# A change to a kernel

A Trainium2 kernel in Tile for eight cores. Each change is traced through the code before it is run; then its result is given, and at the end why.

## The inputs

From the reference program:

~~~python
kernel_name = 'mk_perceiver_d1_seqx_r2_171e0f'
~~~

The reference program's inputs, by name, type and shape, before any split over the cores:

~~~text
x: bfloat16 [16, 64, 512]
ctx_1024: bfloat16 [16, 1601, 512]
L0_xattn_Wq: bfloat16 [512, 512]
L0_xattn_Wk: bfloat16 [512, 512]
L0_xattn_Wv: bfloat16 [512, 512]
L0_xattn_Wp: bfloat16 [512, 512]
L0_xattn_bp: bfloat16 [512]
L0_attn_Wq: bfloat16 [512, 512]
L0_attn_bq: bfloat16 [512]
L0_attn_Wk: bfloat16 [512, 512]
L0_attn_bk: bfloat16 [512]
L0_attn_Wv: bfloat16 [512, 512]
L0_attn_bv: bfloat16 [512]
L0_attn_Wo: bfloat16 [512, 512]
L0_attn_bo: bfloat16 [512]
L0_ffn_W_fc: bfloat16 [2048, 512]
L0_ffn_W_proj: bfloat16 [512, 2048]
~~~

## The kernel

This version passes the check below.

~~~python
from fractions import Fraction
import ml_dtypes
import numpy as np
import concourse.bass as bass
from concourse import mybir
from concourse.kernels.custom_comms.operand import DstId, remote_transfer
from concourse.libnrt import CoreAddress, get_dma_mask_from_physical, logical_to_physical_core_id
from concourse.masks import make_identity
B3 = ("core_a", "core_b", "hbm")
BF = mybir.dt.bfloat16
F32 = mybir.dt.float32
AF = mybir.ActivationFunctionType
OP = mybir.AluOpType
NH, HD, D, NQ, NK, NB = 16, 32, 512, 64, 1601, 2
FF = 2048
EPS = 1e-5
SC = HD ** -0.5
def input_shard_spec():
    return {"x": (B3, None, None), "ctx_1024": (B3, None, None)}
def lif_thresholds(beta=Fraction(9, 10), thr=Fraction(1), steps=5):
    pieces = [(None, None, Fraction(0), Fraction(0), 0)]
    for _ in range(steps):
        new = []
        for lo, hi, a, c, n in pieces:
            cuts = [lo]
            if a > 0:
                t = (thr - c) / a
                if (lo is None or t > lo) and (hi is None or t < hi):
                    cuts.append(t)
            cuts.append(hi)
            for l, h in zip(cuts, cuts[1:]):
                fired = (a > 0 and l is not None and a * l + c >= thr) or (a == 0 and c > thr)
                a2, c2 = beta * a + 1, beta * c - (thr if fired else 0)
                t = (thr - c2) / a2
                if (l is None or t > l) and (h is None or t < h):
                    new.append((l, t, a2, c2, n))
                    new.append((t, h, a2, c2, n + 1))
                else:
                    new.append((l, h, a2, c2, n + (l is not None and a2 * l + c2 >= thr)))
        pieces = new
    out = []
    for (_, h, _, _, n), (l, _, _, _, m) in zip(pieces, pieces[1:]):
        assert h == l and m >= n
        out += [float(h)] * (m - n)
    assert len(out) == steps and pieces[0][4] == 0
    return out
def tables():
    bf = ml_dtypes.bfloat16
    bias = -(2.0 ** np.linspace(-4.0, -0.3, NH))[:, None] * np.arange(NQ)[None, :]
    E = np.repeat(np.exp(bias).reshape(2, 2, 4, NQ).transpose(1, 3, 0, 2).reshape(128, 8)[:, :, None], HD, axis=2).astype(bf)
    ind = np.zeros((4, 128), bf)
    ali = np.zeros((4, 4, 2, NQ), bf)
    for half in range(2):
        a = np.stack([np.stack([bias[4 * (2 * gh + half) + r] for gh in range(2)]) for r in range(4)]) / SC
        hi = a.astype(bf)
        ali[half], ali[2 + half] = hi, (a - hi.astype(np.float64)).astype(bf)
        ind[half, half * 64:half * 64 + 64] = ind[2 + half, half * 64:half * 64 + 64] = 1
    sel = np.zeros((128, 2, NQ), bf)
    for r in range(4):
        for gh in range(2):
            sel[32 * r + gh, gh, :] = 1
    return {"E": E, "ind": ind, "ali": ali, "sel": sel}
def kernel(tc, ins, outs):
    nc = tc.nc
    PS = bass.MemoryType.PSUM
    x, ctx = ins["x"], ins["ctx_1024"]
    cf = ctx.rearrange("b s d -> (b s) d")
    xf = x.rearrange("b s d -> (b s) d")
    taus = lif_thresholds()
    consts = tables()
    with (
        tc.tile_pool(name="w", bufs=1) as wp,
        tc.tile_pool(name="work", bufs=1) as wk,
        tc.tile_pool(name="pt", bufs=3) as ptp,
        tc.tile_pool(name="pm", bufs=3, space=PS) as pm,
        tc.tile_pool(name="pa", bufs=1, space=PS) as pa,
    ):
        nc.scalar.preload_act_table_set("natural_log_exp_and_others")
        def wload(name, shape=(128, 4, 512)):
            return wp.tile(list(shape), BF, name=name)
        yT = wload("yT", (128, 4, NB * NK + 14))
        ytail = wload("ytail", (128, 4, 16))
        x_all = wload("x_all", (128, 512))
        x_row = wload("x_row", (64, 2, 512))
        Wk, Wv, Wq, Wp = (wload(n) for n in ("Wk", "Wv", "Wq", "Wp"))
        aq, ak, av, ao = (wload(n) for n in ("aqT", "akT", "avT", "aoT"))
        fc = wload("fcT", (128, 4, FF))
        pj = wload("pjT", (128, 16, 512))
        bpr, bor = wload("bpr", (64, 512)), wload("bor", (64, 512))
        bq, bk, bv = (wload(n, (128, 4)) for n in ("bq", "bk", "bv"))
        E, ind, ali, sel = (wload(n, c.shape) for n, c in consts.items())
        def natural(w):
            return w.rearrange("(k p) e -> p k e", p=128)
        def tr(out, in_):
            nc.sync.dma_start_transpose(out=out, in_=in_)
        def ytr(a, b):
            tr(yT[:, :, a:b], cf[a:b, :])
        nc.scalar.dma_start(out=Wk[:], in_=natural(ins["L0_xattn_Wk"]))
        ytr(0, 256)
        ytr(256, 512)
        nc.scalar.dma_start(out=x_all[:], in_=xf)
        nc.scalar.dma_start(out=Wv[:], in_=natural(ins["L0_xattn_Wv"]))
        ytr(512, 1024)
        nc.scalar.dma_start(out=Wq[:], in_=natural(ins["L0_xattn_Wq"]))
        for a, b in ((1024, 1616), (1616, 2128), (2128, 2640), (2640, 3200)):
            ytr(a, b)
        tr(ytail[:], cf[3186:3202, :])
        nc.gpsimd.tensor_copy(yT[:, :, 3200:3202], ytail[:, :, 14:16])
        nc.sync.dma_start(out=Wp[:], in_=natural(ins["L0_xattn_Wp"]))
        nc.sync.dma_start(out=x_row[:], in_=x.rearrange("b s d -> s b d"))
        nc.sync.dma_start(out=bpr[:], in_=ins["L0_xattn_bp"][:].partition_broadcast(64))
        nc.sync.dma_start(out=bor[:], in_=ins["L0_attn_bo"][:].partition_broadcast(64))
        for t, (n, c) in zip((E, ind, ali, sel), consts.items()):
            nc.sync.dma_start(out=t[:], in_=nc.inline_tensor(c, name="tbl_" + n)[:])
        with nc.allow_non_contiguous_dma(reason="small bias columns"):
            for t, n in ((bq, "bq"), (bk, "bk"), (bv, "bv")):
                nc.sync.dma_start(out=t[:], in_=ins["L0_attn_" + n].rearrange("(k p) -> p k", p=128))
        for t, n in ((aq, "Wq"), (ak, "Wk"), (av, "Wv"), (ao, "Wo")):
            tr(t[:], ins["L0_attn_" + n][:, :])
        for i in range(4):
            tr(fc[:, :, i * 512:(i + 1) * 512], ins["L0_ffn_W_fc"][i * 512:(i + 1) * 512, :])
        for i in range(4):
            tr(pj[:, i * 4:(i + 1) * 4, :], ins["L0_ffn_W_proj"][:, i * 512:(i + 1) * 512])
        ident = wload("ident", (128, 128))
        make_identity(nc, ident[:])
        ones = wload("ones", (128, 32))
        nc.gpsimd.memset(ones[:], 1.0)
        epsc = wp.tile([128, 1], F32, name="epsc")
        nc.gpsimd.memset(epsc[:], EPS)
        negm = wload("negm", (128, 4, 32))
        nc.gpsimd.memset(negm[:], 0.0)
        def mm(shape, dtype=F32, tag="mm"):
            return pm.tile(list(shape), dtype, tag=tag, name=tag)
        def wtile(shape, dtype, tag):
            return wk.tile(list(shape), dtype, tag=tag, name=tag)
        def rstd_of(mv, n):
            rs = wtile([n, 2], F32, "rs")
            nc.scalar.activation(rs[:, 0:1], mv[:, 1:2], AF.Ln, bias=epsc[:n, :])
            nc.scalar.activation(rs[:, 1:2], rs[:, 0:1], AF.Exp, scale=-0.5)
            return rs[:, 1:2]
        def ln_apply_T(X, mv, n, tag):
            rs = rstd_of(mv, n)
            xn = wtile([n, 512], BF, "xn" + tag)
            for c in range(2):
                cs = slice(c * 256, (c + 1) * 256)
                nc.vector.tensor_scalar(xn[:, cs], X[:, cs], mv[:, 0:1], rs, OP.subtract, OP.mult)
            tp = mm([128, 4, n], BF)
            for k in range(4):
                nc.tensor.transpose(tp[:, k, :], xn[:, k * 128:(k + 1) * 128], ident[:n, :n])
            xT = wtile([128, 4, n], BF, "xT" + tag)
            nc.vector.tensor_copy(xT[:], tp[:])
            return xT
        def recip(out, in_, tag):
            l = wtile([128, 256], F32, tag)
            nc.scalar.activation(l[:], in_, AF.Ln)
            nc.scalar.activation(out, l[:], AF.Exp, scale=-1.0)
        KT = wload("KT", (128, 4, NB * NK))
        V = wload("V", (128, 26, 512))
        QT = wload("QT", (128, 4, 128))
        res = wload("res", (128, 2, 256))
        def kproj(b, c):
            k0 = b * NK + c * 512
            k1 = min(k0 + 512, (b + 1) * NK)
            for g in range(4):
                p = mm([128, 512])
                for k in range(4):
                    nc.tensor.matmul(p[:, :k1 - k0], lhsT=Wk[:, k, g * 128:(g + 1) * 128], rhs=yT[:, k, k0:k1], start=k == 0, stop=k == 3)
                (nc.scalar.copy if g == 3 else nc.vector.tensor_copy)(KT[:, g, k0:k1], p[:, :k1 - k0])
                yield
        def vproj(b, t):
            k0 = b * NK + t * 128
            n = min(128, (b + 1) * NK - k0)
            p = mm([128, 512])
            for k in range(4):
                nc.tensor.matmul(p[:n, :], lhsT=yT[:, k, k0:k0 + n], rhs=Wv[:, k, :], start=k == 0, stop=k == 3)
            (nc.scalar.copy if t % 2 else nc.vector.tensor_copy)(V[:n, b * 13 + t, :], p[:n, :])
        def scores(b, ts):
            sc = pa.tile([128, 4, 512], F32, tag="sc", name="sc")
            for i, t in enumerate(ts):
                k0 = b * NK + t * 128
                n = min(128, (b + 1) * NK - k0)
                for g in range(4):
                    for r in range(4):
                        nc.tensor.matmul(sc[:n, r, i * 256 + g * 64:i * 256 + g * 64 + 64], lhsT=KT[r * 32:(r + 1) * 32, g, k0:k0 + n],
                                         rhs=QT[r * 32:(r + 1) * 32, g, b * 64:(b + 1) * 64], start=True, stop=True, tile_position=(r * 32, 0))
            n = min(128, NK - ts[0] * 128)
            pt = ptp.tile([128, 4, 512], BF, tag="pt", name="pt")
            w = 256 * len(ts)
            nc.scalar.activation(pt[:n, :, :w], sc[:n, :, :w], AF.Exp, scale=SC)
            if len(ts) == 1:
                return pt, pt
            ps = ptp.tile([128, 4, 256], BF, tag="ps", name="ps")
            nc.vector.tensor_add(ps[:], pt[:, :, 0:256], pt[:, :, 256:512])
            return pt, ps
        def pv(b, ts, pts, acc):
            pt, ps = pts
            for i, t in enumerate(ts):
                n = min(128, NK - t * 128)
                last = t == 12
                for g in range(4):
                    for r in range(4):
                        h = 4 * g + r
                        nc.tensor.matmul(acc[r * 32:(r + 1) * 32, g * 64:(g + 1) * 64], lhsT=V[:n, b * 13 + t, h * 32:(h + 1) * 32],
                                         rhs=pt[:n, r, i * 256 + g * 64:i * 256 + (g + 1) * 64], start=False, stop=last,
                                         tile_position=(0, r * 32), skip_group_check=True)
            for r in range(4):
                nc.tensor.matmul(acc[r * 32:(r + 1) * 32, 256:512], lhsT=ones[:n, :], rhs=ps[:n, r, 0:256],
                                 start=False, stop=last, tile_position=(0, r * 32), skip_group_check=True)
        accs = {}
        def xattn(b):
            accs[b] = acc = pa.tile([128, 512], F32, tag="acc", name="acc")
            nc.vector.memset(acc[:], 0.0)
            pend = None
            for c in range(7):
                ts = [2 * c, 2 * c + 1] if c < 6 else [12]
                if c % 2 == 0:
                    yield from kproj(b, c // 2)
                for t in ts:
                    vproj(b, t)
                    yield
                if c == 0 and b == 0:
                    prologue()
                pt = scores(b, ts)
                if pend:
                    pv(b, *pend, acc)
                yield
                pend = (ts, pt)
            pv(b, *pend, acc)
            yield
        xb = wp.tile([64, 2, 512], F32, name="xb")
        bo2 = wp.tile([64, 512], F32, name="bo2")
        bvr = wload("bvr", (128, 4, 64))
        def prologue():
            st = wtile([128, 6], F32, "st")
            nc.vector.bn_stats(st[:], x_all[:])
            mv = wtile([128, 2], F32, "mv")
            nc.vector.bn_aggr(mv[:], st[:])
            xT = ln_apply_T(x_all, mv, 128, "a")
            p = mm([128, 4, 128])
            for g in range(4):
                for k in range(4):
                    nc.tensor.matmul(p[:, g, :], lhsT=Wq[:, k, g * 128:(g + 1) * 128], rhs=xT[:, k, :], start=k == 0, stop=k == 3)
            nc.vector.tensor_copy(QT[:], p[:])
        def side():
            nc.gpsimd.tensor_add(xb[:], x_row[:], bpr[:].unsqueeze(1).to_broadcast([64, 2, 512]))
            nc.gpsimd.tensor_copy(bvr[:], bv[:].unsqueeze(2).to_broadcast([128, 4, 64]))
            p = mm([64, 512])
            for k in range(4):
                nc.tensor.matmul(p[:], lhsT=bvr[:, k, :], rhs=ao[:, k, :], start=k == 0, stop=k == 3)
            nc.vector.tensor_add(bo2[:], p[:], bor[:])
        def out_proj(aT, W, add, tag):
            X = wtile([64, 512], F32, tag)
            st = wtile([64, 2, 6], F32, "st2")
            for c in range(2):
                cs = slice(c * 256, (c + 1) * 256)
                p = mm([64, 256])
                for g in range(4):
                    nc.tensor.matmul(p[:], lhsT=aT[:, g, :], rhs=W[:, g, cs], start=g == 0, stop=g == 3)
                nc.vector.tensor_add(X[:, cs], p[:], add[:, cs])
                nc.vector.bn_stats(st[:, c, :], X[:, cs])
            mv = wtile([64, 2], F32, "mv2")
            nc.vector.bn_aggr(mv[:], st[:].rearrange("p a b -> p (a b)"))
            return X, mv
        def v4(ap):
            return ap.rearrange("p (g q) -> p g q", g=4)
        def tail(b):
            acc = accs[b]
            aT = wtile([128, 4, 64], BF, "aT")
            rec = wtile([128, 256], F32, "rec")
            recip(rec[:], acc[:, 256:512], "lns")
            nc.vector.tensor_tensor(aT[:], v4(acc[:, 0:256]), v4(rec[:]), OP.mult)
            yield
            x1, mv = out_proj(aT, Wp, xb[:, b, :], "x1")
            x1b = wtile([64, 512], F32, "x1b")
            nc.gpsimd.tensor_add(x1b[:], x1[:], bo2[:])
            yield
            n1 = ln_apply_T(x1, mv, 64, "b")
            yield
            qk = []
            for w, bias, nm in ((aq, bq, "q2"), (ak, bk, "k2")):
                p = mm([128, 4, 64])
                for g in range(4):
                    for k in range(4):
                        nc.tensor.matmul(p[:, g, :], lhsT=w[:, k, g * 128:(g + 1) * 128], rhs=n1[:, k, :], start=k == 0, stop=k == 3)
                t = wtile([128, 4, 64], BF, nm)
                nc.vector.tensor_tensor(t[:], p[:], bias[:].unsqueeze(2).to_broadcast([128, 4, 64]), OP.add)
                qk.append(t)
            yield
            sq = pa.tile([128, 4, 512], F32, tag="sc", name="sc")
            for r in range(4):
                nc.tensor.matmul(sq[:, r, 0:128], lhsT=ind[:], rhs=ali[:, r, :, :], start=True, stop=False, skip_group_check=True)
            for g in range(4):
                for r in range(4):
                    h0 = (g % 2) * 64
                    nc.tensor.matmul(sq[h0:h0 + 64, r, (g // 2) * 64:(g // 2) * 64 + 64], lhsT=qk[0][r * 32:(r + 1) * 32, g, :], rhs=qk[1][r * 32:(r + 1) * 32, g, :],
                                     start=False, stop=True, tile_position=(r * 32, h0), skip_group_check=True)
            nc.vector.tensor_reduce(negm[:, :, 0:2], sq[:, :, 0:128].rearrange("p r (c k) -> p r c k", c=2), mybir.AxisListType.X, OP.max, negate=True)
            p = mm([128, 256])
            for k in range(4):
                for b2 in range(2):
                    nc.tensor.matmul(p[b2 * 64:(b2 + 1) * 64, :], lhsT=n1[:, k, :], rhs=av[:, k, :].rearrange("p (a b e) -> p b a e", a=2, b=2)[:, b2],
                                     start=k == 0, stop=k == 3, tile_position=(0, b2 * 64), skip_group_check=True)
            v2 = wtile([128, 8, HD], BF, "v2")
            nc.vector.tensor_tensor(v2[:], p[:].rearrange("p (h d) -> p h d", h=8), E[:], OP.mult)
            yield
            mp = mm([128, 128], BF)
            nc.tensor.transpose(mp[:], negm[:].rearrange("p r c -> p (r c)"), ident[:])
            mT = wtile([128, 128], BF, "mT")
            nc.vector.tensor_copy(mT[:], mp[:])
            sc = pa.tile([128, 4, 512], F32, tag="sc", name="sc")
            hs = [(a, b2, r) for a in range(2) for b2 in range(2) for r in range(4)]
            for a, b2, r in hs:
                nc.tensor.matmul(sc[b2 * 64:(b2 + 1) * 64, r, a * 64:(a + 1) * 64], lhsT=qk[1][r * 32:(r + 1) * 32, 2 * a + b2, :], rhs=qk[0][r * 32:(r + 1) * 32, 2 * a + b2, :],
                                 start=a == 0, stop=False, tile_position=(r * 32, b2 * 64), skip_group_check=True)
            for a, b2, r in hs:
                nc.tensor.matmul(sc[b2 * 64:(b2 + 1) * 64, r, a * 64:(a + 1) * 64], lhsT=sel[r * 32:(r + 1) * 32, a, :], rhs=mT[r * 32:(r + 1) * 32, b2 * 64:(b2 + 1) * 64],
                                 start=False, stop=True, tile_position=(r * 32, b2 * 64), skip_group_check=True)
            p2 = wtile([128, 4, 128], BF, "p2")
            nc.scalar.activation(p2[:], sc[:, :, 0:128], AF.Exp, scale=SC)
            yield
            o = pa.tile([128, 4, 512], F32, tag="sc", name="sc")
            for bank, lhs in ((2, E), (0, v2)):
                for a, b2, r in hs:
                    nc.tensor.matmul(o[r * 32:(r + 1) * 32, bank + b2, a * 64:(a + 1) * 64], lhsT=lhs[b2 * 64:(b2 + 1) * 64, a * 4 + r, :], rhs=p2[b2 * 64:(b2 + 1) * 64, r, a * 64:(a + 1) * 64],
                                     start=True, stop=True, tile_position=(b2 * 64, r * 32), skip_group_check=True)
            oT = wtile([128, 4, 64], BF, "oT")
            rec = wtile([128, 2, 128], F32, "rec2")
            ln2 = wtile([128, 2, 128], F32, "ln2")
            nc.scalar.activation(ln2[:], o[:, 2:4, 0:128], AF.Ln)
            nc.scalar.activation(rec[:], ln2[:], AF.Exp, scale=-1.0)
            nc.vector.tensor_tensor(oT[:].rearrange("p (a b) q -> p b a q", a=2), o[:, 0:2, 0:128].rearrange("p b (a q) -> p b a q", a=2),
                                    rec[:].rearrange("p b (a q) -> p b a q", a=2), OP.mult)
            yield
            x2, mv = out_proj(oT, ao, x1b, "x2")
            yield
            n2 = ln_apply_T(x2, mv, 64, "c")
            x5 = wtile([128, 256], F32, "x5")
            for c in range(2):
                nc.scalar.mul(x5[c * 64:(c + 1) * 64, :], x2[:, c * 256:(c + 1) * 256], 5.0)
            yield
            hT = wtile([128, 16, 64], BF, "hT")
            for f4 in range(4):
                p = mm([128, 4, 64])
                for f in range(4):
                    ff = f4 * 4 + f
                    for k in range(4):
                        nc.tensor.matmul(p[:, f, :], lhsT=fc[:, k, ff * 128:(ff + 1) * 128], rhs=n2[:, k, :], start=k == 0, stop=k == 3)
                rl = wtile([128, 4, 64], F32, "rl")
                nc.scalar.activation(rl[:], p[:], AF.Relu)
                nc.vector.tensor_tensor(hT[:, f4 * 4:(f4 + 1) * 4, :], rl[:], p[:], OP.mult)
                yield
            ys = []
            for c in range(2):
                y = mm([128, 128])
                for f in range(16):
                    for hf in range(2):
                        c0 = hf * 256 + c * 128
                        nc.tensor.matmul(y[hf * 64:(hf + 1) * 64, :], lhsT=hT[:, f, :], rhs=pj[:, f, c0:c0 + 128], start=f == 0, stop=f == 15,
                                         tile_position=(0, hf * 64), skip_group_check=True)
                ys.append(y)
                if c == 0:
                    yield
            for tau in taus:
                for c, y in enumerate(ys):
                    xs = x5[:, c * 128:(c + 1) * 128]
                    nc.vector.scalar_tensor_tensor(xs, y[:], tau, xs, OP.is_gt, OP.add)
            for c in range(2):
                nc.vector.tensor_scalar(res[:, b, c * 128:(c + 1) * 128], x5[:, c * 128:(c + 1) * 128], 0.2, None, OP.mult)
            yield
        warm = wload("warm", (128, 512))
        nc.vector.memset(warm[:], 0.0)
        every = wload("every", (128, 8, 512))
        nc.gpsimd.memset(every[:], 0.0)
        of = outs[0].rearrange("(r b) s (h c) -> h s r b c", b=2, h=2)
        def send(cc, b):
            slot = cc.sems[b]
            cs = slice(b * 256, (b + 1) * 256)
            nc.gpsimd.tensor_copy(every[:, 0, cs], res[:, b, :])
            for arm in tc.SwitchCoreId([mybir.EngineType.Pool], n=128):
                rank = arm.logical % 8
                phys = [logical_to_physical_core_id(arm.logical - rank + r, arm.node_id_4) for r in range(8)]
                if rank == 0:
                    if b == 0:
                        cc.wait_entry_barrier(synchronizes=[every[:, 1:8, :]])
                    n = sum(get_dma_mask_from_physical(p, phys[0]).bit_count() for p in phys[1:])
                    cc.wait_inc(slot, n, acquire=[every[:, 1:8, cs]])
                else:
                    to = CoreAddress.from_physical(phys[0])
                    cc.remote_dma_fused([remote_transfer(
                        dst_ids=[DstId(rid=to.rid, pnc=to.pnc)], dma_engine_mask=get_dma_mask_from_physical(phys[rank], phys[0]),
                        remote_sem=slot.sem, src=res[:, b, :], dst=every[:, rank, cs])])
        def store(b):
            for h in range(2):
                nc.sync.dma_start(out=of[h, :, :, b, :], in_=every[h * 64:(h + 1) * 64, :, b * 256:(b + 1) * 256])
        PE = {mybir.EngineType.PE}
        with tc.manual_schedule(engines=PE):
            pw = mm([128, 512])
            for _ in range(8):
                nc.tensor.matmul(pw[:], lhsT=warm[:, 0:128], rhs=warm[:], start=True, stop=True)
            for _ in xattn(0):
                pass
            side()
            t0, t1 = tail(0), tail(1)
            for i, _ in enumerate(xattn(1)):
                if i >= 10 and i % 3 == 0:
                    next(t0, None)
            live = True
            while live:
                next(t1)
                live = next(t0, 0) != 0
        with tc.collective(replica_groups=[list(range(8))], shared_outs=[every[:, 1:8, :]], sems=2) as cc:
            send(cc, 0)
            with tc.manual_schedule(engines=PE):
                for _ in t1:
                    pass
            send(cc, 1)
        store(0)
        store(1)
~~~

## The check

Each version is built for the chip and then run in the instruction-level simulator with its race detector on. The run must end, and the outputs must be finite and agree with the reference within bounds. A version can fail by a data race, a semaphore race, a deadlock, NaN or inf, wrong values, a read of memory that it has not written, or a refusal by the build. The simulator fills memory that was never written with NaN and refuses most reads of bytes that still belong to an earlier tile. Tile gives a tile its slot at its first write; tiles of one tag take their slots in the order in which the code first writes them, while other ready work may be reordered; a deadlock over slots is found when the kernel is built.

## Change 1, to the kernel above

~~~diff
--- before.py
+++ after.py
@@ -375,11 +375,11 @@
         def send(cc, b):
             slot = cc.sems[b]
             cs = slice(b * 256, (b + 1) * 256)
-            nc.gpsimd.tensor_copy(every[:, 0, cs], res[:, b, :])
             for arm in tc.SwitchCoreId([mybir.EngineType.Pool], n=128):
                 rank = arm.logical % 8
                 phys = [logical_to_physical_core_id(arm.logical - rank + r, arm.node_id_4) for r in range(8)]
                 if rank == 0:
+                    nc.gpsimd.tensor_copy(every[:, 0, cs], res[:, b, :])
                     if b == 0:
                         cc.wait_entry_barrier(synchronizes=[every[:, 1:8, :]])
                     n = sum(get_dma_mask_from_physical(p, phys[0]).bit_count() for p in phys[1:])
@@ -402,7 +402,7 @@
             side()
             t0, t1 = tail(0), tail(1)
             for i, _ in enumerate(xattn(1)):
-                if i >= 10 and i % 3 == 0:
+                if i >= 22 and i % 3 == 0:
                     next(t0, None)
             live = True
             while live:
~~~

### Trace

1. Hunk one moves `nc.gpsimd.tensor_copy(every[:, 0, cs], res[:, b, :])` from before the switch into its `rank == 0` arm; it touches slot 0 of `every`, `res`, and the Pool queue. Hunk two raises `i >= 10` to `i >= 22`, moving `tail(0)` steps later; it touches PE order, the `work` tags (one slot each), and PSUM tags `mm` (3), `sc` and `acc` (1 each).

2. Who needs slot 0 of `every`? Only `store` reads it. On ranks 1 to 7 it now holds the zeros of `nc.gpsimd.memset(every[:], 0.0)`, so it is written and finite. Those ranks never receive slots 1 to 7 either, and before the change put their own batch in slot 0, so they held no full result even then. Rank 0 alone gathers, and still copies.

3. Is the moved copy legal and ordered? It is SBUF to SBUF on Pool, the switch's engine. Its input `res[:, b, :]` comes from the DVE multiply in the tail's last step, a dependence Tile tracks; the other arms already read `res` as a DMA source. The entry barrier and `wait_inc` name slots 1 to 7, disjoint from slot 0. The sync-queue store depends on the copy through the tile `every`. How the arms' semaphore counts are evened is not printed; the remote DMA also sits in only some arms.

4. Trip counts. `xattn(1)` yields 16 (kproj) + 13 (vproj) + 7 + 1 = 37, so i runs 0 to 36. Before, 12, 15, ..., 36 gave nine advances; now 24, 27, 30, 33, 36 give five. `tail` yields 15 times: s1 aT, s2 x1, s3 n1, s4 qk, s5 sq/v2, s6 p2, s7 oT, s8 x2, s9 n2/x5, s10–13 hT, s14 y0, s15 y1 and `res`. The loop then pairs t1 s1 with t0 s6, up to t1 s10 with t0 s15, then t1 s11 with t0's end. `next(t1)` never exhausts; four steps remain for the `for _ in t1`.

5. Does `acc` lock up? The memset of acc1 at i=0 needs acc0 released; acc0's readers are now emitted at i=24. `pv(1, ...)` first sits before the yield at i=9, so PE waits there. The readers are the ACT Ln into `lns` and the DVE multiply into `aT`, both fresh like `rec` between them, needing only `pv(0)`. ACT and DVE are not manually ordered, so they go ahead. No cycle.

6. Which tags now overlap between tails? `x1b`: t1 s2 writes it before t0 s8 reads the old one. The Pool add waits for t0 s8; PE between them runs t0 s7 and the t1 s3 transposes, which need `x1`, not `x1b`. The wait ends.

7. `x5`: t1 s9 writes it by ACT before t0 s15 finishes with the old one. t1 s9's transposes use `xnc`; t1 s10 uses `n2`. Neither needs x5, so t0 s15 is reached.

8. `hT`: t1 s10's DVE write waits until the y1 matmuls of t0 s15 have read the old hT, meanwhile holding its `mm` tile p. Slots in order: tp of t1 s9, y0, p, y1. Can y1 get one? tp is freed by the copy into `xTc`, whose old readers s10–13 lie earlier on PE. So y0, p and y1 occupy at most three slots. y1 completes, old hT is freed, p drains; the tau operations free y0 and y1 before t1 s11's p. `rl` is held by t1 s10 alone. This closes.

9. Remaining tags: `mv2` runs t1 s2, read t1 s3, then t0 s8, read t0 s9. `q2`, `k2`, `v2`, `p2` and `xTb` end in t0 before t1 starts them (v2: t0 s7 against t1 s5, which follows t0 s9). `negm` goes t0 s5, s6, then t1 s5. `sc` goes through t0 s5, s6, s7 before t1 s5, and follows the last scores.

10. PSUM bits: the Trainium skill's PSUM page has a starting matmul clear bits over its bank and quadrants. Each interleaved tile has its own bank, so no group's bits are cleared by the other tail.

11. Weighing: values are unchanged on rank 0, and every new slot wait resolves. The riskiest access is t1 s10's `hT` write, closed because y1 still gets an `mm` slot and can run. The arm-local copy leaves a small doubt. The forecast is a pass.

Verdict before the run: it passes the check (chance of passing: 83 in 100).

### Result

The version passed the check.

## Why change 1 passed

A near version deadlocked:

~~~text
concourse.bass_interp.DeadlockException: Deadlock detected!
Tile x5_2033 (needed by I-2034, InstActivation from kernel.py::339) is waiting for a slot of tag 'x5' (without tag= or offset=, a tile's tag is its name) of pool 'work' (bufs=1); all of that tag's slots are held by x5_1919.
Tile xTc_2031 (needed by I-2032, InstTensorCopy from kernel.py::151) is waiting for a slot of tag 'xTc' (without tag= or offset=, a tile's tag is its name) of pool 'work' (bufs=1); all of that tag's slots are held by xTc_1917.
If the tiles on a line above must be live at the same time, raise bufs= for their tag or give some of them another tag.
[cut]
~~~

From that version to this one:

~~~diff
--- before.py
+++ after.py
@@ -403,5 +403,5 @@
             t0, t1 = tail(0), tail(1)
             for i, _ in enumerate(xattn(1)):
-                if i >= 30 and i % 3 == 0:
+                if i >= 22 and i % 3 == 0:
                     next(t0, None)
             live = True
~~~

Tags `xTc` and `hT` of `wk` have one slot each, so tail 1 must not need one on the PE queue before tail 0's last PE use of it. `if i >= 22 and i % 3 == 0` sets that lead: i = 24, 27, 30, 33, 36 give tail 0 five steps, so tail 1's step 9 follows tail 0's step 13, the last `fc` matmuls that read the old `xTc`.

With `i >= 30` only 30, 33, 36 remain, three steps. Tail 1's step 9 then follows tail 0's step 11. Its `tensor_copy(xT[:], tp[:])` needs the slot that tail 0's steps 12 and 13 still read. On the manually ordered PE, tail 1's step 10 reads the new tile and stands before tail 0's step 13: a cycle. The message names this wait, `xTc_2031` against `xTc_1917`. It also lists `x5_2033` against `x5_1919`; that wait exists in the passing version too, where PE still reaches the y1 matmuls, after which the tau operations and the final DVE multiply release the old `x5`, so it is likely a consequence.

With five steps the tightest place is `hT`: the y1 matmuls must run while tail 1's step 10 holds an `mm` tile. y0, that tile and y1 take at most the three slots of `bufs=3`. The rule is the code's `bufs=1` and PE order; the message shows the wait.

On a chip. No chip run of this version is shown, and a pass in the simulator leaves that open.

The trace in hindsight. Step 8 decided it: it puts the old `xTc` readers, "s10–13", earlier on PE than tail 1's step 9 and counts y0, p and y1 into three `mm` slots. Recounted: 37 trips, 15 yields, five advances, and the pairing of tail 1's step 1 with tail 0's step 6 all hold. Step 3 left open how the arms' counts are evened: arms may announce different totals, and a reader after the join, such as `store`, waits for the largest. Step 8's claim that the tau operations free y0 and y1 before the next p rests on a guess about slot timing; p's own slot is also released once the old `hT` is free. The pass settles the doubt about the copy moved into the arm, in the simulator.

To carry over. When a change shifts the interleaving of two generators on a manually ordered engine, recount the lead in steps and check, for each one-slot tag, that the leader's last reader on that engine precedes the follower's first use of the new tile on that engine; count the PSUM tiles held meanwhile.
